# A change to a kernel

A Trainium2 kernel in raw Bass. Each change is traced through the code before it is run; then its result is given, and at the end why.

## The inputs

From the reference program:

~~~python
kernel_name = 'mk_audio_tower_d1_tok_audfeat1024_r4_9bf7d6'
~~~

The reference program's inputs, by name, type and shape:

~~~text
x: float32 [16, 256, 256]
L0_tok_W: float32 [512, 256]
L0_tok_b: float32 [256]
L0_attn_Wq: float32 [1024, 256]
L0_attn_Wk: float32 [1024, 256]
L0_attn_Wv: float32 [1024, 256]
L0_attn_Wo: float32 [256, 1024]
L0_attn_bo: float32 [256]
L0_ffn_router_w: float32 [256, 8]
L0_ffn_w1: float32 [8, 256, 256]
L0_ffn_w2: float32 [8, 256, 256]
L0_ffn_shared_gate_up: float32 [256, 512]
L0_ffn_shared_down: float32 [256, 256]
L0_ffn_shared_gate_w: float32 [256, 1]
~~~

## The kernel

This version passes the check below. Parts that the changes do not touch are left out, as marked.

~~~python
from contextlib import ExitStack
import concourse.bass as bass
from concourse import mybir
P = 128
B, N, D = 16, 256, 256
DC = D // P
HEADS, DH = 16, 64
INNER = HEADS * DH
PAIRS = HEADS // 2
GROUPS = B // 2
GT = 4
GR = GT * P
E, F = 8, 256
FC = F // P
UNITS = 2 * PAIRS
SCALE = DH ** -0.5
EPS_LN, EPS_SM = 1e-5, 1e-10
ROWS = B * N
TOP = 2
SHIFT = 7
# ... lines 21 to 27 stand in the diff
ACT = mybir.ActivationFunctionType
F32 = mybir.dt.float32
F32R = mybir.dt.float32r
BF16 = mybir.dt.bfloat16
U32 = mybir.dt.uint32
AX_X = mybir.AxisListType.X
def f32(ap):
    return ap.bitcast(F32)
def three(pe, out, wh, wl, xh, xl, start, stop):
    pe.matmul(out, wl, xh, start=start, stop=False, skip_group_check=True)
    pe.matmul(out, wh, xl, start=False, stop=False, skip_group_check=True)
    return pe.matmul(out, wh, xh, start=False, stop=stop, skip_group_check=True)
def build(nc, x, tok_w, tok_b, wq, wk, wv, wo, bo, router_w, w1, w2, gate_up, down, gate_w, out):
    x_rows = x.rearrange("b (h p) d -> p (b h) d", p=P)
    with ExitStack() as ctx:
        resid = ctx.enter_context(nc.sbuf_tensor("resid", [P, B * N // P, D], F32))
        ident = ctx.enter_context(nc.sbuf_tensor("ident", [P, P], F32))
        half_neg = ctx.enter_context(nc.sbuf_tensor("half_neg", [P, GT], F32))
        shares = ctx.enter_context(nc.sbuf_tensor("shares", [P, B * N // P, TOP + 1], F32))
        tile_expert = ctx.enter_context(nc.sbuf_tensor("tile_expert", [1, TILES // HALF], U32))
        tile_in = ctx.enter_context(nc.sbuf_tensor("tile_in", [1, TILES], U32))
        z_dram = nc.dram_tensor("z_rows", (GROUPS, P, GT, D), F32).ap()
        x_slots = nc.dram_tensor("expert_in_rows", (E * CAP + SPARE * P, XW), F32).ap()
        y_rows = nc.dram_tensor("expert_out_rows", (ROWS * TOP + (E + SPARE) * P, D), F32).ap()
        z = ctx.enter_context(nc.sbuf_tensor("z", [P, GT, D], F32))
        norm_sems = [ctx.enter_context(nc.semaphore(n)) for n in ("bn_stats", "mean_var_ready", "var_eps_ready",
                                                                  "rstd_ready", "z_ready")]
        with ExitStack() as weights:
            qkv_parts = [weights.enter_context(nc.sbuf_tensor(n, [P, DC, INNER], F32R))
                         for n in ("wq_hi", "wq_lo", "wk_hi", "wk_lo", "wv_hi", "wv_lo")]
            wo_parts = [weights.enter_context(nc.sbuf_tensor(n, [P, PAIRS, D], F32R))
# ... lines 59 to 63 left out
        expert_phase(nc, w1, w2, gate_up, down, out, resid, z, ident, shares,
                     (tile_expert, tile_in), z_dram, x_slots, y_rows)
def token_phase(nc, x, x_rows, tok_w, tok_b, wq, wk, wv, wo, resid, z, norm_sems, ident, half_neg,
                qkv_parts, wo_parts):
    with ExitStack() as ctx:
        def sb(name, shape, dt=F32):
            return ctx.enter_context(nc.sbuf_tensor(name, shape, dt))
        def sem(name):
            return ctx.enter_context(nc.semaphore(name))
        xin = [sb(f"xin{i}", [P, GT, D]) for i in range(2)]
        xT_hi, xT_lo = (sb(n, [P, DC, GR], F32R) for n in ("xT_hi", "xT_lo"))
        hT = sb("hT", [P, DC, GR])
        raw = [sb(f"raw_{n}", [P, INNER // P, D]) for n in "qkv"]
        raw_o = sb("raw_o", [P, DC, INNER])
        tokw = sb("tokw", [P, 2 * DC, D])
        tokw_hi, tokw_lo = (sb(n, [P, DC, D], F32R) for n in ("tokw_hi", "tokw_lo"))
        ro = sb("ro", [B, D])
# ... lines 81 to 104 left out
        for w in range(3):
            for c in range(DC):
                for half in range(2):
                    src = [(raw[w][:, 4 * half + r, c * P:(c + 1) * P]) for r in range(4)]
                    dst = [qkv_parts[2 * w + k][:, c, 512 * half:512 * half + 512] for k in range(2)]
# ... lines 110 to 129 left out
        def _(pool):
# ... lines 131 to 136 left out
            pool.tensor_scalar(var_eps[:], mean_var[:, :, 1], EPS_LN, None, ALU.add).then_inc(s_var, 1)
# ... lines 138 to 147 left out
        def _(pe):
# ... lines 149 to 185 left out
            def rows(g):
# ... lines 187 to 191 left out
                for j in range(2):
                    for t in range(2):
                        for c in range(DC):
                            o = t * D + c * P
                            m = pe.transpose(h_ps[j][:, o:o + P], hT[:, c, (2 * j + t) * P:(2 * j + t + 1) * P], ident[:])
                    m.then_inc(s_h, 1)
            for g in range(GROUPS):
                group(g, g == GROUPS - 1)
                weights(g)
                rows(g)
# ... lines 202 to 233 left out
        def _(dve):
# ... lines 235 to 240 left out
            for e in range(DC):
                m = dve.tensor_scalar(rbias[:, e, :], h_ps[1][:, e * B:(e + 1) * B], bcol[:, e:e + 1], None, ALU.add)
# ... lines 243 to 248 left out
            for g in range(GROUPS):
                if g + 1 < GROUPS:
                    x_lo(g + 1)
                for j in range(per_group):
# ... lines 253 to 256 left out
                    dve.scalar_tensor_tensor(out=lo, in0=src, scalar=banks[n][3], in1=f32(hi), op0=ALU.mult,
# ... lines 258 to 267 left out
                elif g == GT + 1:
                    dve.wait_ge(s_rstd, 1)
                    for t in range(GT):
                        dve.tensor_scalar(z[:, t, :], resid[:, t, :], mean_var[:, t, 0:1], rstd[:, t:t + 1],
                                          ALU.subtract, ALU.mult).then_inc(s_z, 1)
def attention_phase(nc, bo, router_w, gate_w, resid, z, norm_sems, ident, half_neg, qkv_parts, wo_parts, shares,
# ... lines 274 to 277 left out
    with ExitStack() as ctx:
        def sb(name, shape, dt=F32):
            return ctx.enter_context(nc.sbuf_tensor(name, shape, dt))
        def bank(name):
            return ctx.enter_context(nc.psum_tensor(name, [P, 512], F32))
        def sem(name):
            return ctx.enter_context(nc.semaphore(name))
        bo_row = sb("bo_row", [P, D])
        zT_hi, zT_lo = (sb(n, [P, DC, GR], F32R) for n in ("zT_hi", "zT_lo"))
        qk = [[[sb(f"{n}_{part}{i}", [P, GR], F32R) for part in ("hi", "lo")] for n in "qk"] for i in range(2)]
        v = [sb(f"v{i}", [P, GT, 2 * P]) for i in range(2)]
        prob = [sb(f"prob{i}", [P, 2, 2, N]) for i in range(2)]
        probT = [sb(f"probT{i}", [P, 2, 2, N]) for i in range(2)]
        oT_hi, oT_lo = (sb(n, [P, PAIRS, GR], F32R) for n in ("oT_hi", "oT_lo"))
        nmax = [sb(f"nmax{i}", [P, 4]) for i in range(2)]
        rsum = [sb(f"rsum{i}", [P, 4]) for i in range(2)]
        rsum_eps = sb("rsum_eps", [P, 4])
        rinv = [sb(f"rinv{i}", [P, 4]) for i in range(2)]
        stats = sb("stats", [P, GT, 6])
        mean_var = sb("mean_var", [P, GT, 2])
        var_eps = sb("var_eps", [P, GT])
        rstd = sb("rstd", [P, GT])
        stats2, mean_var2 = sb("stats2", [P, GT, 6]), sb("mean_var2", [P, GT, 2])
        var_eps2, rstd2 = sb("var_eps2", [P, GT]), sb("rstd2", [P, GT])
        s_ps = [bank(f"s_ps{h}") for h in range(2)]
        pT_ps = [bank(f"pT_ps{h}") for h in range(2)]
        o_ps = bank("o_ps")
        proj_ps = [bank(f"proj_ps{j}") for j in range(2)]
# ... lines 306 to 314 stand in the diff
        logitsT = sb("logitsT", [P, GR])
        logits = sb("logits", [P, GT, E + 1])
        row_nmax = sb("row_nmax", [P, GT])
        expo = sb("expo", [P, GT, E + 1])
        esum = sb("esum", [P, GT])
        einv = sb("einv", [P, GT])
        gate_den = sb("gate_den", [P, GT, 1])
        probs = sb("probs", [P, GT, E])
        top = sb("top", [P, GT, 8])
        top_at = sb("top_at", [P, GT, 8], U32)
        top_f = sb("top_f", [P, GT, 8])
        hot = sb("hot", [P, TOP, GT, E])
        taken = sb("taken", [P, GT, E], BF16)
        before = sb("before", [P, P], BF16)
        ones = sb("ones", [P, P], BF16)
        run = sb("run", [P, GT + 1, E])
        ranks = sb("ranks", [P, 2, GT, E])
        first_exp = sb("first_exp", [P, 1])
        place = sb("place", [P, GT, E])
        picked = sb("picked", [P, TOP, GT, E])
        slot_f = sb("slot_f", [P, GT, TOP])
        slot_now = sb("slot_now", [P, GT, TOP], U32)
        iota_u = sb("iota_u", [P, E], U32)
        iota = sb("iota", [P, E])
        dest_u = sb("dest_u", [P, GT], U32)
        fill = sb("fill", [1, E], U32)
        tiles_u = sb("tiles_u", [P, E], U32)
# ... lines 342 to 355 stand in the diff
        s_before0 = sem("before_set")
        s_st2, s_mv2, s_var2, s_rstd2, s_z2 = (sem("row_stats"), sem("row_mean_var"), sem("row_var_eps"),
                                               sem("row_rstd"), sem("z2_ready"))
        s_zt2, s_zh2, s_zl2 = sem("z2T_in_psum"), sem("z2T_hi_ready"), sem("z2T_lo_ready")
# ... lines 360 to 366 stand in the diff
        s_mask = sem("masked_key_zeroed")
        s_S, s_max, s_exp = sem("scores"), sem("neg_max"), sem("exps")
        s_sum, s_rinv, s_nA, s_nB, s_nB1 = sem("sum_eps"), sem("sum_inverse"), sem("normal_A"), sem("normal_B0"), sem("normal_B1")
        s_T, s_pA, s_pB = sem("transposed"), sem("probT_A"), sem("probT_B")
        s_o, s_oh, s_ol = sem("o_in_psum"), sem("oT_hi_ready"), sem("oT_lo_ready")
        s_qk, s_qkh, s_qkl = sem("qk_in_psum"), sem("qk_hi_ready"), sem("qk_lo_ready")
        s_v, s_ve = sem("v_in_psum"), sem("v_ready")
        s_zt, s_zh, s_zl = sem("zT_in_psum"), sem("zT_hi2"), sem("zT_lo2")
        s_st, s_mv, s_var, s_rstd, s_z = norm_sems
        s_bias = sem("bo_added")
        s_wo, s_woe = sem("out_rows_in_psum"), sem("out_rows_added")
        s_go, s_pgo = sem("vector_wait_met"), sem("pool_wait_met")
        FREE_P = 4
        FREE_B = 1
# ... lines 381 to 390 stand in the diff
                pad(eng, x_slots[bass.ds(at, P), :], e)
        block = ctx.enter_context(nc.Block())
        @block.sync
        def _(sp):
            sp.dma_start(bo_row[:], bo.rearrange("(a d) -> a d", a=1).broadcast_to([P, D])).then_inc(s_bo, 16)
            sp.wait_ge(s_r_zero, 1)
# ... lines 397 to 403 stand in the diff
            with sp.Fori(0, GROUPS - 1) as r:
# ... lines 405 to 412 stand in the diff
            fill_up(sp, range(0, E, 2))
            sp.wait_ge(s_zst, 16 * GROUPS)
            sp.wait_ge(s_fill, 32 * (E + SPARE))
        @block.tensor
        def _(pe):
            pe.sem_inc(s_T, FREE_P)
            def transpose_z(g, free):
                pe.wait_ge(s_z, GT * g + GT)
                for c in range(DC):
                    if free:
                        pe.wait_ge(s_qkl, UNITS * g - 1 + c)
                    for t in range(GT):
# ... lines 425 to 433 left out
            def project_v(g, j):
                t, cols = j % 4, slice((j // 4) * 2 * P, (j // 4 + 1) * 2 * P)
                rows = slice(t * P, (t + 1) * P)
                for c in range(DC):
                    m = three(pe, v_ps[:, 0:2 * P], zT_hi[:, c, rows], zT_lo[:, c, rows], wv_hi[:, c, cols],
                              wv_lo[:, c, cols], c == 0, c == DC - 1)
                m.then_inc(s_v, 1)
            def scores(g, i, free):
# ... lines 442 to 447 left out
                for qt in range(2):
                    rows = slice(b * N + qt * P, b * N + (qt + 1) * P)
                    for n, (a, k) in enumerate(((q_lo, k_hi), (q_hi, k_lo), (q_hi, k_hi))):
                        for h in range(2):
                            part = slice(h * DH, (h + 1) * DH)
                            m = pe.matmul(s_ps[h][:, qt * N:(qt + 1) * N], a[part, rows], k[part, keys],
# ... lines 454 to 468 left out
            def values(g, i):
# ... lines 470 to 475 left out
                for kt in range(2):
                    for h in range(2):
                        col = (pair % 2) * P + h * DH
                        m = pe.matmul(o_ps[h * DH:(h + 1) * DH, 0:N], vt[:, 2 * b + kt, col:col + DH],
                                      probT[u_par(i)][:, h, kt, :], start=kt == 0, stop=kt == 1)
                m.then_inc(s_o, 1)
            def output_rows(g, last):
                for j in range(2):
                    pe.wait_ge(s_ol, UNITS * g + UNITS - 1 + j + FREE_B)
                    pe.wait_ge(s_qkl, UNITS * g + UNITS + (-1 if last else 3) + j)
                    for t in (2 * j, 2 * j + 1):
                        rows = slice(t * P, (t + 1) * P)
                        for pair in range(PAIRS):
                            m = three(pe, proj_ps[j][:, (t % 2) * D:(t % 2 + 1) * D], oT_hi[:, pair, rows],
                                      oT_lo[:, pair, rows], wo_hi[:, pair, :], wo_lo[:, pair, :],
                                      pair == 0, pair == PAIRS - 1)
                    m.then_inc(s_wo, 1)
            def router_step(g, i):
                r, ps = g - 1, proj_ps[(i + 1) % 2]
                if i in (3, 4):
                    c = i - 3
                    if c == 0:
                        pe.wait_ge(s_z2, GT * r + GT)
                    idle_bank(g, i)
                    for t in range(GT):
                        m = pe.transpose(ps[:, t * P:(t + 1) * P], z2[:, t, c * P:(c + 1) * P], ident[:])
                    m.then_inc(s_zt2, 1)
                elif i == 5:
# ... lines 504 to 509 left out
                elif i == 6:
# ... lines 511 to 515 left out
                elif i == 10:
# ... lines 517 to 524 left out
            def router_bank_read(g, i):
# ... lines 526 to 528 left out
                elif i == 6:
                    pe.wait_ge(s_lgs, r + 1)
                elif i == 7:
                    pe.wait_ge(s_lr, r + 1)
                elif i == 11:
                    pe.wait_ge(s_rank_read, r + 1)
            def group(g, first, last):
                for i in range(UNITS):
# ... lines 537 to 541 left out
                    elif not last:
# ... lines 543 to 582 left out
            pe.wait_ge(s_r, 2)
            with pe.Fori(1, GROUPS - 1) as g:
# ... lines 585 to 592 left out
        def _(act):
            act.sem_inc(s_pA, FREE_B)
# ... lines 595 to 620 left out
            def probT_a(g, i):
                act.wait_ge(s_T, 2 * (UNITS * g + i) + 1 + FREE_P)
                act.activation(probT[u_par(i)][:, 0, :, :], pT_ps[0][:].rearrange("p (k q) -> p k q", k=2),
# ... lines 624 to 627 left out
            def router_step(g, i):
# ... lines 629 to 632 left out
                elif i == 5:
                    act.wait_ge(s_lg, 2 * r + 1)
                    act.activation(logitsT[:], ps[:], ACT.Copy).then_inc(s_lgs, 1)
                elif i == 7:
# ... lines 637 to 675 left out
            act.activation(r_hi[:], r_pad[:], ACT.Copy).then_inc(s_r, 1)
            group(0, True, False)
            with act.Fori(1, GROUPS - 1) as g:
# ... lines 679 to 684 left out
        def _(dve):
            dve.sem_inc(s_pB, FREE_B)
            dve.sem_inc(s_ol, FREE_B)
            dve.sem_inc(s_woe, FREE_W)
            for i in range(2):
                dve.memset(prob[i][:, :, :, 0:1], 0.0).then_inc(s_mask, 1)
            def layernorm_stats(g, t):
                dve.bn_stats(stats[:, t, :], resid[:, GT * g + t, :]).then_inc(s_st, 1)
                dve.wait_ge(s_st, GT * g + t + 1)
                dve.sem_inc(s_go, 1)
                dve.bn_aggr(mean_var[:, t, :], stats[:, t, :]).then_inc(s_mv, 1)
            def layernorm_apply(g, t):
                dve.wait_ge(s_rstd, g + 1)
                dve.tensor_scalar(z[:, t, :], resid[:, GT * g + t, :], mean_var[:, t, 0:1], rstd[:, t:t + 1],
                                  ALU.subtract, ALU.mult).then_inc(s_z, 1)
            def maxima(g, i, h):
                dve.wait_ge(s_S, 2 * (UNITS * g + i) + h + 1)
                dve.tensor_reduce(nmax[u_par(i)][:, 2 * h:2 * h + 2],
                                  s_ps[h][:].rearrange("p (q k) -> p q k", q=2)[:, :, 1:N], AX_X, ALU.max,
# ... lines 704 to 712 left out
            def normalise_a(g, i):
                u, k = UNITS * g + i, u_par(i)
                dve.wait_ge(s_exp, 2 * u + 2)
                dve.tensor_scalar(rsum_eps[:], rsum[k][:], EPS_SM, None, ALU.add).then_inc(s_sum, 1)
# ... lines 717 to 719 left out
                for qt in range(2):
                    m = dve.tensor_scalar(prob[k][:, 0, qt, 1:N], prob[k][:, 0, qt, 1:N], rinv[k][:, qt:qt + 1], None,
                                          ALU.mult)
                m.then_inc(s_nA, 1)
            def probT_b(g, i):
                dve.wait_ge(s_T, 2 * (UNITS * g + i) + 2 + FREE_P)
                dve.tensor_copy(probT[u_par(i)][:, 1, :, :],
# ... lines 727 to 732 left out
            def add_rows(g):
                dve.wait_ge(s_bias, GT * g + GT)
                for j in range(2):
                    rows = resid[:, bass.ds(GT * g + 2 * j, 2), :]
                    dve.wait_ge(s_wo, 2 * g + j + 1)
                    dve.tensor_tensor(rows, proj_ps[j][:].rearrange("p (t d) -> p t d", t=2), rows,
                                      ALU.add).then_inc(s_woe, 1)
            def after(ins, sem, steps, r, n):
                ins.then_inc(sem, 1)
                dve.wait_ge(sem, steps * r + n)
                if not isinstance(r, int):
                    dve.sem_inc(s_go, 1)
            def probabilities(r):
                dve.wait_ge(s_ex, r + 1)
                dve.tensor_scalar(gate_den[:], expo[:, :, E:E + 1], 1.0, None, ALU.add)
                after(dve.reciprocal(einv[:], esum[:]), s_chain, CHOICE_STEPS, r, 1)
                for t in range(GT):
                    m = dve.tensor_scalar(probs[:, t, :], expo[:, t, 0:E], einv[:, t:t + 1], None, ALU.mult)
# ... lines 751 to 754 left out
            def best_two(r):
# ... lines 756 to 758 left out
                here = bass.ds(GT * r, GT)
                dve.tensor_copy(shares[:, here, 0:TOP], top[:, :, 0:TOP])
                dve.reciprocal(shares[:, here, TOP:TOP + 1], gate_den[:])
                dve.wait_ge(s_chain, CHOICE_STEPS * r + 4)
                after(dve.tensor_copy(top_f[:], top_at[:]), s_chain, CHOICE_STEPS, r, 5)
            def one_hot(r):
                for n in range(TOP):
# ... lines 766 to 768 left out
                dve.tensor_tensor(taken[:], hot[:, 0], hot[:, 1], ALU.add).then_inc(s_taken, 1)
            def places(r):
                after(dve.tensor_copy(run[:, 0, :], run[:, GT, :]), s_chain2, PLACE_STEPS, r, 1)
                dve.wait_ge(s_rank_read, r + 1)
                for t in range(GT):
                    after(dve.tensor_tensor(run[:, t + 1, :], ranks[:, 1, t, :], run[:, t, :], ALU.add),
                          s_chain2, PLACE_STEPS, r, t + 2)
                dve.tensor_tensor(place[:], ranks[:, 0], run[:, 0:GT, :], ALU.add).then_inc(s_placed, 1)
            def row_slots(r):
                dve.wait_ge(s_placed, r + 1)
                for n in range(TOP):
                    m = dve.tensor_tensor(picked[:, n], hot[:, n], place[:], ALU.mult)
                after(m, s_chain2, PLACE_STEPS, r, GT + 2)
                for n in range(TOP):
                    m = dve.tensor_reduce(slot_f[:, :, n], picked[:, n], AX_X, ALU.add)
                after(m, s_chain2, PLACE_STEPS, r, GT + 3)
                dve.tensor_copy(slot_now[:], slot_f[:]).then_inc(s_slot, 1)
            def router_banks(g, i):
# ... lines 787 to 791 left out
                elif i == 7:
# ... lines 793 to 795 left out
                    dve.tensor_reduce(row_nmax[:], logits[:, :, 0:E], AX_X, ALU.max, negate=True).then_inc(s_nm, 1)
                elif i == 11:
                    dve.wait_ge(s_rank, r + 1)
                    dve.tensor_copy(ranks[:].rearrange("p a t e -> p (a t e)"), ps[:, 0:2 * GT * E]).then_inc(s_rank_read, 1)
            def router_rows(g, i):
                r = g - 1
                if i in (0, 1):
# ... lines 803 to 805 left out
                    for t in (2 * i, 2 * i + 1):
                        dve.wait_ge(s_st2, GT * r + t + 1)
                        dve.sem_inc(s_go, 1)
                        dve.bn_aggr(mean_var2[:, t, :], stats2[:, t, :]).then_inc(s_mv2, 1)
                elif i == 2:
                    dve.wait_ge(s_z2_free, r + 1)
                    dve.wait_ge(s_rstd2, r + 1)
                    for t in range(GT):
                        dve.tensor_scalar(z2[:, t, 0:D], resid[:, GT * r + t, :], mean_var2[:, t, 0:1], rstd2[:, t:t + 1],
                                          ALU.subtract, ALU.mult).then_inc(s_z2, 1)
                elif 8 <= i < 13:
                    (probabilities, best_two, one_hot, places, row_slots)[i - 8](r)
            def tables():
                step = [0]
                def done(ins):
                    step[0] += 1
                    ins.then_inc(s_table, 1)
                    dve.wait_ge(s_table, step[0])
                dve.tensor_copy(fill[:], run[0:1, GT, :]).then_inc(s_tail, 1)
                done(dve.scalar_tensor_tensor(out=tiles_f[:], in0=iota[:], scalar=-float(CAP), in1=run[:, GT, :],
                                              op0=ALU.mult, op1=ALU.add))
                done(dve.tensor_scalar(tiles_u[:], tiles_f[:], float(P - 1), None, ALU.add))
# ... lines 828 to 852 stand in the diff
                dve.tensor_tensor(tile_expert[:, 1:], words[:, 1:], before_half, ALU.add)
            def group(g, first, last, stats_ahead):
                for i in range(UNITS):
                    nxt = (g, i + 1) if i + 1 < UNITS else (g + 1, 0)
                    has_next = i + 1 < UNITS or not last
                    tile = (g + (i + 4) // UNITS, (i + 4) % UNITS)
                    has_tile = i + 4 < UNITS or not last
                    if i == UNITS - 4 and not last:
                        z_lo(g + 1)
                    if has_next:
                        maxima(*nxt, 0)
                    if not first:
                        router_banks(g, i)
                    if has_next:
                        maxima(*nxt, 1)
                    probT_b(g, i)
                    if not first:
                        router_rows(g, i)
                    if not last and 3 <= i < 3 + GT:
                        layernorm_apply(g + 1, i - 3)
                    if stats_ahead and i >= UNITS - GT:
                        layernorm_stats(g + 2, i - (UNITS - GT))
                    if has_next:
                        normalise_a(*nxt)
                    if has_tile:
                        qk_lo(*tile)
# ... lines 879 to 886 stand in the diff
            for j in range(4):
                qk_lo(0, j)
                if j == 1:
                    maxima(0, 0, 0)
                    maxima(0, 0, 1)
                    normalise_a(0, 0)
            dve.wait_ge(s_r, 1)
# ... lines 894 to 900 stand in the diff
            group(0, True, False, True)
            with dve.Fori(1, GROUPS - 2) as g:
                group(g, False, False, True)
            group(GROUPS - 2, False, False, False)
            group(GROUPS - 1, False, True, False)
            for i in range(UNITS):
                router_banks(GROUPS, i)
                router_rows(GROUPS, i)
            tables()
        @block.gpsimd
        def _(pool):
# ... lines 912 to 922 stand in the diff
            pool.affine_select(out=before[:], in_=ones[:], compare_op=ALU.is_gt, fill=0.0, base=0, pattern=[[1, P]],
                               channel_multiplier=-1).then_inc(s_before0, 1)
            def layernorm_rstd(g):
                pool.wait_ge(s_mv, GT * g + GT)
                pool.sem_inc(s_pgo, 1)
                pool.tensor_scalar(var_eps[:], mean_var[:, :, 1], EPS_LN, None, ALU.add).then_inc(s_var, 1)
                pool.wait_ge(s_var, g + 1)
                pool.tensor_tensor(rstd[:], var_eps[:], half_neg[:], ALU.pow).then_inc(s_rstd, 1)
            def add_bias(g, t):
                pool.wait_ge(s_z, GT * g + t + 1)
                rows = resid[:, GT * g + t, :]
                pool.tensor_tensor(rows, rows, bo_row[:], ALU.add).then_inc(s_bias, 1)
            def normalise_b(g, i):
                k = u_par(i)
                pool.wait_ge(s_rinv, UNITS * g + i + 1)
                pool.sem_inc(s_pgo, 1)
                pool.tensor_scalar(prob[k][:, 1, 0, 1:N], prob[k][:, 1, 0, 1:N], rinv[k][:, 2:3], None,
                                   ALU.mult).then_inc(s_nB, 1)
            def router_step(g, i):
                r = g - 1
                if i == 1:
                    pool.wait_ge(s_mv2, GT * r + GT)
                    pool.sem_inc(s_pgo, 1)
# ... lines 946 to 969 stand in the diff
                        normalise_b(g, i + 1)
                    elif not last:
                        normalise_b(g + 1, 0)
                    if not first:
                        router_step(g, i)
                    if i == 0 and not last:
                        layernorm_rstd(g + 1)
                    if 9 <= i < 9 + GT and not last:
                        add_bias(g + 1, i - 9)
            pool.wait_ge(s_bo, 16)
            normalise_b(0, 0)
            for t in range(GT):
                add_bias(0, t)
            group(0, True, False)
            with pool.Fori(1, GROUPS - 1) as g:
                group(g, False, False)
# ... lines 986 to 993 stand in the diff
                 y_rows):
    tile_expert, tile_in = tile_tables
    UNROLL = 2 * HALF
    TURNS = TILES // UNROLL
# ... lines 998 to 1003 stand in the diff
        def bank(name):
            return ctx.enter_context(nc.psum_tensor(name, [P, 512], F32))
        def sem(name):
            return ctx.enter_context(nc.semaphore(name))
        up_space = sb("up_space", [P, DC * E * F])
        raw_up = up_space[:].rearrange("p (c e f) -> p c e f", c=DC, e=E)
        back = [up_space[:, k * GT * TOP * D:(k + 1) * GT * TOP * D].rearrange("p (t k d) -> p t k d", t=GT, k=TOP)
                for k in range(2)]
        raw_down = sb("raw_down", [P, FC, E, D])
        raw_gu, raw_sd = sb("raw_gu", [P, DC, 2 * F]), sb("raw_sd", [P, FC, D])
        up_hi, up_lo = (sb(n, [P, DC, E, F], F32R) for n in ("up_hi", "up_lo"))
        dn_hi, dn_lo = (sb(n, [P, FC, E, D], F32R) for n in ("dn_hi", "dn_lo"))
        gu_hi, gu_lo = (sb(n, [P, DC, 2 * F], F32R) for n in ("gu_hi", "gu_lo"))
        sd_hi, sd_lo = (sb(n, [P, FC, D], F32R) for n in ("sd_hi", "sd_lo"))
        xg = [sb(f"xg{k}", [P, XW]) for k in range(BUFS)]
# ... lines 1019 to 1022 left out
        yg = [sb(f"yg{k}", [P, D]) for k in range(UNROLL)]
        zT_hi, zT_lo = (sb(n, [P, DC, GR], F32R) for n in ("z3T_hi", "z3T_lo"))
        h_full = sb("h_full", [P, FC, GR])
        h_hi, h_lo = (sb(n, [P, FC, GR], F32R) for n in ("h_hi", "h_lo"))
# ... lines 1027 to 1033 left out
        s_raw_gu = sem("shared_in")
        s_w_hi, s_w, s_half, s_gu_w = sem("expert_hi"), sem("expert_split"), sem("expert_hi_by_pool"), sem("shared_split")
        s_x_in = [sem(f"xg{k}_in") for k in range(BUFS)]
# ... lines 1037 to 1045 left out
        s_rows, s_all, s_out = sem("shared_rows_in_psum"), sem("rows_complete"), sem("out_stored")
# ... lines 1047 to 1050 left out
        s_pgo = sem("pool_wait_met2")
        def load_expert(eng, e):
            eng.dma_start(raw_up[:, :, e, :], w1[e].rearrange("(c p) f -> p c f", p=P)).then_inc(s_raw[e], 16)
            eng.dma_start(raw_down[:, :, e, :], w2[e].rearrange("(c p) d -> p c d", p=P)).then_inc(s_raw[e], 16)
        def uses(r, k):
            return USES * r + k // BUFS
        block = ctx.enter_context(nc.Block())
        @block.sync
        def _(sp):
            def load(r, k, first):
                n = UNROLL * r + k
                if not first:
                    sp.wait_ge(s_xT, n - BUFS + 1)
                    sp.wait_ge(s_at, n - BUFS + 1)
                at = sp.value_load(tile_in[0:1, bass.ds(n, 1)], min_val=0, max_val=E * CAP + (SPARE - 1) * P)
                sp.dma_start(xg[k % BUFS][:], x_slots[bass.ds(at, P), :]).then_inc(s_x_in[k % BUFS], 16)
            def load_back(g, k):
                sp.dma_start(back[k].rearrange("p t k d -> p (t k d)"),
                             y_rows[bass.ds(TOP * GR * g, TOP * GR), :].rearrange("(p s) d -> p (s d)", s=TOP * GT)
                             ).then_inc(s_back[k], 16)
# ... lines 1071 to 1091 stand in the diff
            for k in range(UNROLL):
                sp.wait_ge(s_st[k], 16 * TURNS)
            for k in range(2):
                load_back(k, k)
            with sp.Fori(0, GROUPS // 2 - 1) as h:
                for k in range(2):
                    sp.wait_ge(s_used, 2 * GT * h + GT * k + GT)
                    load_back(2 * h + k + 2, k)
# ... lines 1100 to 1106 stand in the diff
                pe.wait_ge(s_x_in[k % BUFS], 16 * (uses(r, k) + 1))
                for c in range(DC):
                    m = pe.transpose(xT_ps[k % 2][:, c * P:(c + 1) * P], xg[k % BUFS][:, c * P:(c + 1) * P], ident[:])
                m.then_inc(s_xT, 1)
            def experts_of(r, half):
                word = pe.value_load(tile_expert[0:1, bass.ds(2 * r + half, 1)], min_val=0, max_val=E ** (HALF + 2) - 1)
                e = {HALF * half + k: (word >> (BITS * (k + 1))) & (E - 1) for k in range(-1, HALF + 1)}
                pe.wait_ge(s_w, e[HALF * half + HALF] + 1)
                return e
            def up(r, k, e):
                n = UNROLL * r + k
                pe.wait_ge(s_xl, n + 1)
                for c in range(DC):
                    cols = slice(c * P, (c + 1) * P)
                    m = three(pe, hg_ps[k % 2][:, 0:F], xgT_hi[k % 2][:, cols], xgT_lo[k % 2][:, cols],
                              up_hi[:, c, bass.ds(e, 1), :], up_lo[:, c, bass.ds(e, 1), :], c == 0, c == DC - 1)
# ... lines 1123 to 1129 left out
            def down_rows(r, k, e):
                n = UNROLL * r + k
                pe.wait_ge(s_hl, n + 1)
                for c in range(FC):
                    cols = slice(c * P, (c + 1) * P)
                    m = three(pe, y_ps[k % 2][:, 0:D], hgT_hi[k % 2][:, cols], hgT_lo[k % 2][:, cols],
                              dn_hi[:, c, bass.ds(e, 1), :], dn_lo[:, c, bass.ds(e, 1), :], c == 0, c == FC - 1)
                m.then_inc(s_y, 1)
            def turn(r, first, last):
                e = experts_of(r, 0)
                for k in range(UNROLL):
# ... lines 1141 to 1147 left out
                    if k == HALF - 1:
# ... lines 1149 to 1154 left out
            with pe.Fori(1, TURNS - 1) as r:
                turn(r, False, False)
            last_expert = turn(TURNS - 1, False, True)
# ... lines 1158 to 1174 left out
            def shared_rows(g, first):
                pe.wait_ge(s_hlo, FC * g + FC)
                for half in range(2):
                    if not first:
                        pe.wait_ge(s_all, GT * (g - 1) + 2 * half + 2)
                    for t in (2 * half, 2 * half + 1):
                        rows = slice(t * P, (t + 1) * P)
                        for c in range(FC):
                            m = three(pe, y_ps[half][:, (t % 2) * D:(t % 2 + 1) * D], h_hi[:, c, rows], h_lo[:, c, rows],
                                      sd_hi[:, c, :], sd_lo[:, c, :], c == 0, c == FC - 1)
                    m.then_inc(s_rows, 1)
            pe.wait_ge(s_xl, TILES)
            transpose_z(0)
            down_rows(TURNS - 1, UNROLL - 1, last_expert)
# ... lines 1189 to 1193 left out
            pe.wait_ge(s_yc, TILES)
            shared_rows(0, True)
            with pe.Fori(2, GROUPS - 1) as g:
# ... lines 1197 to 1203 left out
        def _(act):
# ... lines 1205 to 1233 left out
            for e in range(BY_POOL):
                load_expert(act, e)
# ... lines 1236 to 1242 left out
            with act.Fori(1, TURNS - 1) as r:
                turn(r, False, False)
            turn(TURNS - 1, False, True)
# ... lines 1246 to 1261 left out
            def scale_first(g, k, at):
                act.activation(share_first[:], shares[:, bass.ds(GT * g, GT), 0:1], ACT.Copy).then_inc(s_share1, 1)
# ... lines 1264 to 1268 left out
            def group(g, first, next_z, load_z):
# ... lines 1270 to 1272 left out
                if load_z:
                    act.dma_start(z[:], z_dram[bass.ds(g + 2, 1)].rearrange("a p t d -> p (a t) d")).then_inc(s_z_in, 16)
# ... lines 1275 to 1278 left out
            with act.Fori(0, GROUPS // 2 - 2) as h:
# ... lines 1280 to 1290 left out
        def _(dve):
# ... lines 1292 to 1296 left out
            def x_lo(r, k):
# ... lines 1298 to 1303 left out
                dve.tensor_copy(y_at[k][:], xg[k % BUFS][:, D:D + 1]).then_inc(s_at, 1)
# ... lines 1305 to 1309 left out
            def y_copy(r, k):
                n = UNROLL * r + k
                dve.wait_ge(s_y, n + 1)
                dve.tensor_copy(yg[k][:], y_ps[k % 2][:, 0:D]).then_inc(s_yc, 1)
# ... lines 1314 to 1325 left out
            with dve.Fori(1, TURNS - 1) as r:
                turn(r, False, False)
            turn(TURNS - 1, False, True)
            y_copy(TURNS - 1, UNROLL - 1)
# ... lines 1330 to 1333 left out
            def product(g, c):
                dve.wait_ge(s_silu, FC * g + c + 1)
                dve.wait_ge(s_gu, 2 * FC * g + 2 * c + 2)
                dve.tensor_tensor(h_full[:, c, :], up_ps[c][:], h_full[:, c, :], ALU.mult).then_inc(s_prod, 1)
            def add_second(g, k):
                dve.tensor_copy(share_now[:], shares[:, bass.ds(GT * g, GT), 1:TOP]).then_inc(s_share, 1)
                dve.wait_ge(s_share, g + 1)
                for t in range(GT):
                    rows = resid[:, GT * g + t, :]
                    dve.wait_ge(s_first, GT * g + t + 1)
                    dve.scalar_tensor_tensor(out=rows, in0=back[k][:, t, 1, :], scalar=share_now[:, t, :], in1=rows,
                                             op0=ALU.mult, op1=ALU.add).then_inc(s_used, 1)
            def add_shared(g):
                dve.tensor_copy(gate_now[:], shares[:, bass.ds(GT * g, GT), TOP:TOP + 1]).then_inc(s_gate, 1)
                dve.wait_ge(s_gate, g + 1)
                for half in range(2):
                    dve.wait_ge(s_rows, 2 * g + half + 1)
                    dve.wait_ge(s_used, GT * g + 2 * half + 2)
                    for t in (2 * half, 2 * half + 1):
                        rows = resid[:, GT * g + t, :]
                        dve.scalar_tensor_tensor(out=rows, in0=y_ps[half][:, (t % 2) * D:(t % 2 + 1) * D],
                                                 scalar=gate_now[:, t, :], in1=rows, op0=ALU.mult,
                                                 op1=ALU.add).then_inc(s_all, 1)
# ... lines 1357 to 1366 left out
            with dve.Fori(0, GROUPS // 2 - 1) as h:
# ... lines 1368 to 1373 left out
        def _(pool):
# ... lines 1375 to 1382 left out
            def split_expert(e):
                pool.wait_ge(s_raw[e], 32)
                if e == BY_POOL:
                    pool.wait_ge(s_w, BY_POOL)
                split(e - BY_POOL, [(raw_up[:, :, e, :], up_hi[:, :, e, :], up_lo[:, :, e, :]),
                                    (raw_down[:, :, e, :], dn_hi[:, :, e, :], dn_lo[:, :, e, :])], s_w)
            def split_shared():
                pool.wait_ge(s_raw_gu, 32)
                split(E - BY_POOL, [(raw_gu[:], gu_hi[:], gu_lo[:]), (raw_sd[:], sd_hi[:], sd_lo[:])], s_gu_w)
            def scatter(r, k):
# ... lines 1393 to 1395 left out
                pool.sem_inc(s_pgo, 1)
                pool.indirect_dma_start(y_rows, bass.IndirectOffsetOnAxis(ap=y_at[k][:, 0:1], axis=0), yg[k][:], None
# ... lines 1398 to 1407 left out
            with pool.Fori(2, TURNS) as r:
# ... lines 1409 to 1414 left out
            def add_first(g, k):
                for t in range(GT):
                    rows = resid[:, GT * g + t, :]
                    pool.wait_ge(s_scaled, GT * g + t + 1)
                    pool.tensor_tensor(rows, rows, back[k][:, t, 0, :], ALU.add).then_inc(s_first, 1)
            shared_lo(0)
            with pool.Fori(0, GROUPS // 2 - 1) as h:
# ... lines 1422 to 1430 left out
_OUT = ((B, N - 1, D), "float32")
# ... lines 1432 to 1446 left out
~~~

## The check

Each version is built for the chip and then run in the instruction-level simulator with its race detector on. The run must end, and the outputs must be finite and agree with the reference within bounds. A version can fail by a data race, a semaphore race, a deadlock, NaN or inf, wrong values, a read of memory that it has not written, or a refusal by the build. The simulator fills memory that was never written with NaN and refuses most reads of bytes that still belong to an earlier tile.

## Change 1, to the kernel above

~~~diff
--- before.py
+++ after.py
@@ -21,7 +21,7 @@
 HALF = 6
 BITS = 3
 CAP = ROWS + P
-XW = D + 8
+XW = D + 4
 TILES = -(-(TOP * ROWS // P + E - 1) // (2 * HALF)) * 2 * HALF
 SPARE = TILES - TOP * ROWS // P
 ALU = mybir.AluOpType
@@ -306,9 +306,9 @@
         v_ps = bank("v_ps")
         r_pad = sb("r_pad", [P, DC, P])
         r_hi, r_lo = (sb(n, [P, DC, P], F32R) for n in ("r_hi", "r_lo"))
-        z2 = sb("z2", [P, GT, XW])
+        z2_twice = sb("z2", [P, TOP, GT, XW])
+        z2 = z2_twice[:, 0]
         dest = sb("dest", [P, GT])
-        pad_x = sb("pad_x", [P, D])
         pad_u, pad_at = sb("pad_u", [P, E + SPARE, XW - D], U32), sb("pad_at", [P, E + SPARE, XW - D])
         skips = sb("skips", [P, E])
         z2T_hi, z2T_lo = (sb(n, [P, DC, GR], F32R) for n in ("z2T_hi", "z2T_lo"))
@@ -342,14 +342,13 @@
         tiles_f = sb("tiles_f", [P, E])
         ends = sb("ends", [1, E])
         turn_u = sb("turn_u", [1, TILES + HALF], U32)
-        turn_f = sb("turn_f", [1, TILES + HALF])
-        place_value = sb("place_value", [1, TILES // HALF, HALF])
-        words = sb("words", [1, TILES // HALF])
+        turn_f = r_pad[0:1, 0, 0:TILES + HALF]
+        place_value = r_pad[0:1, 1, 0:TILES].rearrange("a (w k) -> a w k", k=HALF)
+        words = r_pad[0:1, 1, TILES:TILES + TILES // HALF]
         past, past_rows = (v[i][0:1].rearrange("a t d -> a (t d)")[:, 0:E * (TILES + HALF)].rearrange("a (e t) -> a e t", e=E)
                            for i in range(2))
-        table_e = sb("table_e", [1, TILES + HALF])
-        table_r = sb("table_r", [1, TILES + HALF])
-        rows_f = sb("rows_f", [1, TILES + HALF])
+        table_e, table_r, rows_f = (probT[0][0:1, 0, n, 0:TILES + HALF] if n < 2 else probT[0][0:1, 1, 0, 0:TILES + HALF]
+                                    for n in range(3))
         s_bo = sem("bo_in")
         s_r_zero, s_r_in, s_r = sem("router_padded"), sem("router_in"), sem("r_hi_then_r_lo_ready")
         s_iotas, s_consts = sem("iotas"), sem("router_constants")
@@ -360,7 +359,7 @@
         s_lg, s_lgs, s_lr = sem("logitsT_then_logits_in_psum"), sem("logitsT_ready"), sem("logits_ready")
         s_nm, s_ex, s_chain, s_chain2 = sem("row_max"), sem("row_exps"), sem("router_step"), sem("place_step")
         s_taken, s_rank, s_rank_read, s_slot = sem("taken_ready"), sem("ranks_in_psum"), sem("ranks_read"), sem("slots_ready")
-        s_scat = [sem(f"rows{t}_scattered") for t in range(GT)]
+        s_scat = sem("rows_scattered")
         s_zst, s_z2_free, s_tail, s_table = sem("z_stored"), sem("z2_free"), sem("fill_ready"), sem("table_step")
         s_dest, s_marked = sem("dest_ready"), sem("rows_marked")
         s_fill, s_placed = sem("fill_stored"), sem("places_ready")
@@ -381,10 +380,11 @@
         FREE_W = 2
         CHOICE_STEPS, PLACE_STEPS = 6, GT + 3
         def pad(eng, rows, n):
-            eng.dma_start(rows[:, 0:D], pad_x[:]).then_inc(s_fill, 16)
+            eng.dma_start(rows[:, 0:D], bo_row[:]).then_inc(s_fill, 16)
             eng.dma_start(rows[:, D:], pad_at[:, n, :]).then_inc(s_fill, 16)
         def fill_up(eng, experts):
-            eng.wait_ge(s_iotas, 5)
+            eng.wait_ge(s_iotas, 4)
+            eng.wait_ge(s_bo, 16)
             eng.wait_ge(s_tail, 1)
             for e in experts:
                 at = eng.value_load(fill[0:1, e:e + 1], min_val=e * CAP, max_val=e * CAP + ROWS)
@@ -397,7 +397,8 @@
             sp.dma_start(r_pad[:, :, 0:E], router_w.rearrange("(c p) e -> p c e", p=P)).then_inc(s_r_in, 16)
             sp.dma_start(r_pad[:, :, E:E + 1], gate_w.rearrange("(c p) e -> p c e", p=P),
                          allow_slow_non_contiguous=True).then_inc(s_r_in, 16)
-            sp.wait_ge(s_iotas, 5)
+            sp.wait_ge(s_iotas, 4)
+            sp.wait_ge(s_bo, 16)
             for n in range(SPARE):
                 pad(sp, x_slots[E * CAP + n * P:E * CAP + (n + 1) * P, :], E + n)
             sp.sem_inc(s_z2_free, 1)
@@ -405,8 +406,7 @@
                 sp.wait_ge(s_z2, GT * r + GT)
                 sp.dma_start(z_dram[bass.ds(r, 1)].rearrange("a p t d -> p (a t) d"), z2[:, :, 0:D]).then_inc(s_zst, 16)
                 sp.wait_ge(s_zst, 16 * r + 16)
-                for t in range(GT):
-                    sp.wait_ge(s_scat[t], 16 * TOP * r + 16 * TOP)
+                sp.wait_ge(s_scat, 16 * GT * TOP * (r + 1))
                 sp.sem_inc(s_z2_free, 1)
             sp.wait_ge(s_z2, GT * GROUPS)
             sp.dma_start(z_dram[GROUPS - 1], z2[:, :, 0:D]).then_inc(s_zst, 16)
@@ -828,25 +828,25 @@
                 done(dve.tensor_scalar(tiles_u[:], tiles_u[:], SHIFT, None, ALU.logical_shift_right))
                 done(dve.tensor_copy(tiles_f[:], tiles_u[:]))
                 dve.tensor_scalar(skips[:], tiles_f[:], -float(P), float(CAP), ALU.mult, ALU.add)
-                dve.tensor_scalar(rows_f[:], turn_f[:], float(P), None, ALU.mult)
+                dve.tensor_scalar(rows_f, turn_f, float(P), None, ALU.mult)
                 done(dve.tensor_copy(ends[:, 0:1], tiles_f[0:1, 0:1]))
                 for e in range(1, E):
                     done(dve.tensor_tensor(ends[:, e:e + 1], ends[:, e - 1:e], tiles_f[0:1, e:e + 1], ALU.add))
                 for e in range(E):
-                    dve.tensor_scalar(past[:, e, :], turn_f[:], ends[:, e:e + 1], None, ALU.is_ge)
-                    m = dve.tensor_scalar(past_rows[:, e, :], turn_f[:], ends[:, e:e + 1], skips[0:1, e:e + 1],
+                    dve.tensor_scalar(past[:, e, :], turn_f, ends[:, e:e + 1], None, ALU.is_ge)
+                    m = dve.tensor_scalar(past_rows[:, e, :], turn_f, ends[:, e:e + 1], skips[0:1, e:e + 1],
                                           ALU.is_ge, ALU.mult)
                 done(m)
-                dve.tensor_reduce(table_e[:], past.rearrange("a e t -> a t e"), AX_X, ALU.add)
-                done(dve.tensor_reduce(table_r[:], past_rows.rearrange("a e t -> a t e"), AX_X, ALU.add))
-                dve.tensor_scalar(table_e[:], table_e[:], float(E - 1), None, ALU.min)
-                done(dve.tensor_tensor(table_r[:], table_r[:], rows_f[:], ALU.add))
+                dve.tensor_reduce(table_e, past.rearrange("a e t -> a t e"), AX_X, ALU.add)
+                done(dve.tensor_reduce(table_r, past_rows.rearrange("a e t -> a t e"), AX_X, ALU.add))
+                dve.tensor_scalar(table_e, table_e, float(E - 1), None, ALU.min)
+                done(dve.tensor_tensor(table_r, table_r, rows_f, ALU.add))
                 dve.tensor_copy(tile_in[:], table_r[:, 0:TILES])
                 done(dve.tensor_tensor(past_rows[:, 0, 0:TILES], table_e[:, 0:TILES],
-                                       place_value[:].rearrange("a w k -> a (w k)"), ALU.mult))
-                done(dve.tensor_reduce(words[:], past_rows[:, 0, 0:TILES].rearrange("a (w k) -> a w k", k=HALF), AX_X, ALU.add))
+                                       place_value.rearrange("a w k -> a (w k)"), ALU.mult))
+                done(dve.tensor_reduce(words, past_rows[:, 0, 0:TILES].rearrange("a (w k) -> a w k", k=HALF), AX_X, ALU.add))
                 behind = table_e[:, HALF:].rearrange("a (w k) -> a w k", k=HALF)
-                done(dve.scalar_tensor_tensor(out=words[:], in0=behind[:, :, 0], scalar=float(E ** (HALF + 1)), in1=words[:],
+                done(dve.scalar_tensor_tensor(out=words, in0=behind[:, :, 0], scalar=float(E ** (HALF + 1)), in1=words,
                                               op0=ALU.mult, op1=ALU.add))
                 before_half = table_e[:, 0:TILES - HALF].rearrange("a (w k) -> a w k", k=HALF)[:, :, HALF - 1]
                 dve.tensor_copy(tile_expert[:, 0:1], words[:, 0:1])
@@ -879,8 +879,6 @@
                     o_lo(g, i)
                 add_rows(g)
             dve.memset(ones[:], 1.0).then_inc(s_consts, 1)
-            for k in range(HALF):
-                dve.memset(place_value[:, :, k:k + 1], float(E ** (k + 1)))
             for t in range(2):
                 layernorm_stats(1, t)
             z_lo(0)
@@ -894,7 +892,10 @@
             dve.tensor_tensor(r_lo[:], r_pad[:], f32(r_hi[:]), ALU.subtract).then_inc(s_r, 1)
             dve.wait_ge(s_iotas, 2)
             dve.tensor_copy(iota[:], iota_u[:])
-            dve.tensor_copy(turn_f[:], turn_u[:])
+            dve.wait_ge(s_r, 2)
+            dve.tensor_copy(turn_f, turn_u[:])
+            for k in range(HALF):
+                dve.memset(place_value[:, :, k:k + 1], float(E ** (k + 1)))
             dve.tensor_scalar(run[:, GT, :], iota_u[:], float(CAP), None, ALU.mult)
             for t in range(2, GT):
                 layernorm_stats(1, t)
@@ -912,11 +913,10 @@
             pool.memset(r_pad[:], 0.0).then_inc(s_r_zero, 1)
             pool.iota(iota_u[:], pattern=[[1, E]], base=0, channel_multiplier=0).then_inc(s_iotas, 1)
             pool.iota(turn_u[:], pattern=[[1, TILES + HALF]], base=0, channel_multiplier=0).then_inc(s_iotas, 1)
-            pool.memset(z2[:, :, D:], 0.0)
-            pool.memset(pad_x[:], 0.0).then_inc(s_iotas, 1)
+            pool.memset(z2_twice[:, :, :, D:], 0.0)
             pool.iota(pad_u[:], pattern=[[P, E + SPARE], [0, XW - D]], base=ROWS * TOP, channel_multiplier=1)
             pool.iota(dest_u[:], pattern=[[TOP, GT]], base=0, channel_multiplier=TOP * GT).then_inc(s_iotas, 1)
-            pool.wait_ge(s_iotas, 4)
+            pool.wait_ge(s_iotas, 3)
             pool.tensor_scalar(dest[:], dest_u[:], float(-TOP * GR), None, ALU.add)
             pool.tensor_copy(pad_at[:], pad_u[:]).then_inc(s_iotas, 1)
             pool.wait_ge(s_consts, 1)
@@ -946,24 +946,25 @@
                     pool.tensor_scalar(var_eps2[:], mean_var2[:, :, 1], EPS_LN, None, ALU.add).then_inc(s_var2, 1)
                     pool.wait_ge(s_var2, r + 1)
                     pool.tensor_tensor(rstd2[:], var_eps2[:], half_neg[:], ALU.pow).then_inc(s_rstd2, 1)
+                elif i == 4:
+                    pool.tensor_scalar(dest[:], dest[:], float(TOP * GR), None, ALU.add).then_inc(s_dest, 1)
+                    pool.wait_ge(s_dest, r + 1)
+                    pool.sem_inc(s_pgo, 1)
+                    for n in range(TOP):
+                        m = pool.tensor_scalar(z2_twice[:, n, :, D], dest[:], float(n), None, ALU.add)
+                    pool.wait_ge(s_z2, GT * r + GT)
+                    pool.sem_inc(s_pgo, 1)
+                    pool.tensor_copy(z2_twice[:, 1, :, 0:D], z2[:, :, 0:D]).then_inc(s_marked, 1)
                 elif i >= UNITS - GT:
-                    n, half = divmod(i - (UNITS - GT), 2)
-                    if i == UNITS - GT:
-                        pool.tensor_scalar(dest[:], dest[:], float(TOP * GR), None, ALU.add).then_inc(s_dest, 1)
+                    t = i - (UNITS - GT)
+                    if t == 0:
+                        pool.wait_ge(s_marked, r + 1)
                         pool.wait_ge(s_slot, r + 1)
                         pool.sem_inc(s_pgo, 1)
-                        pool.wait_ge(s_dest, r + 1)
-                    for t in (2 * half, 2 * half + 1):
-                        if n > 0:
-                            pool.wait_ge(s_scat[t], 16 * TOP * r + 16)
-                        pool.sem_inc(s_pgo, 1)
-                        pool.tensor_scalar(z2[:, t, D:D + 1], dest[:, t:t + 1], float(n), None,
-                                           ALU.add).then_inc(s_marked, 1)
-                        pool.wait_ge(s_marked, TOP * GT * r + GT * n + t + 1)
-                        pool.sem_inc(s_pgo, 1)
+                    for n in range(TOP):
                         pool.indirect_dma_start(
                             x_slots, bass.IndirectOffsetOnAxis(ap=slot_now[:, t, n:n + 1], axis=0),
-                            z2[:, t, :], None).then_inc(s_scat[t], 16)
+                            z2_twice[:, n, t, :], None).then_inc(s_scat, 16)
             def group(g, first, last):
                 for i in range(UNITS):
                     if i + 1 < UNITS:
@@ -986,8 +987,7 @@
             group(GROUPS - 1, False, True)
             for i in range(UNITS):
                 router_step(GROUPS, i)
-            for t in range(GT):
-                pool.wait_ge(s_scat[t], 16 * TOP * GROUPS)
+            pool.wait_ge(s_scat, 16 * GROUPS * GT * TOP)
 def u_par(i):
     return i % 2
 def expert_phase(nc, w1, w2, gate_up, down, out, resid, z, ident, shares, tile_tables, z_dram, x_slots,
@@ -998,6 +998,7 @@
     BUFS = 6
     USES = UNROLL // BUFS
     BY_POOL = 2
+    HEAD = 16
     with ExitStack() as ctx:
         def sb(name, shape, dt=F32):
             return ctx.enter_context(nc.sbuf_tensor(name, shape, dt))
@@ -1071,21 +1072,27 @@
             def store_group(g):
                 sp.wait_ge(s_all, GT * g + GT)
                 rows = resid[:, bass.ds(GT * g, GT), :].rearrange("p (b h) d -> p b h d", h=2)
-                sp.dma_start(out[bass.ds(2 * g, 2), 0:P - 1, :].rearrange("b p d -> p b d"),
-                             rows[1:P, :, 0, :]).then_inc(s_out, 16)
+                sp.dma_start(out[bass.ds(2 * g, 2), HEAD - 1:P - 1, :].rearrange("b p d -> p b d"),
+                             rows[HEAD:P, :, 0, :]).then_inc(s_out, 16)
+                sp.dma_start(out[bass.ds(2 * g, 2), 0:HEAD - 1, :].rearrange("b p d -> p b d"),
+                             rows[1:HEAD, :, 0, :]).then_inc(s_out, 16)
                 sp.dma_start(out[bass.ds(2 * g, 2), P - 1:N - 1, :].rearrange("b p d -> p b d"),
                              rows[:, :, 1, :]).then_inc(s_out, 16)
             for k in range(BUFS):
                 load(0, k, True)
-            for e in range(BY_POOL, E):
-                load_expert(sp, e)
-            sp.dma_start(raw_gu[:], gate_up.rearrange("(c p) f -> p c f", p=P)).then_inc(s_raw_gu, 16)
-            sp.dma_start(raw_sd[:], down.rearrange("(c p) d -> p c d", p=P)).then_inc(s_raw_gu, 16)
             def turn(r, last):
                 for k in range(UNROLL):
                     if k + BUFS < UNROLL or not last:
                         load(r + (k + BUFS) // UNROLL, (k + BUFS) % UNROLL, False)
-            with sp.Fori(0, TURNS - 1) as r:
+            for e in range(BY_POOL, 4):
+                load_expert(sp, e)
+            for k in range(UNROLL):
+                load((k + BUFS) // UNROLL, (k + BUFS) % UNROLL, False)
+                if k < E - 4:
+                    load_expert(sp, 4 + k)
+            sp.dma_start(raw_gu[:], gate_up.rearrange("(c p) f -> p c f", p=P)).then_inc(s_raw_gu, 16)
+            sp.dma_start(raw_sd[:], down.rearrange("(c p) d -> p c d", p=P)).then_inc(s_raw_gu, 16)
+            with sp.Fori(1, TURNS - 1) as r:
                 turn(r, False)
             sp.dma_start(z[:], z_dram[0]).then_inc(s_z_in, 16)
             turn(TURNS - 1, True)
@@ -1100,7 +1107,7 @@
                     store_group(2 * h + k)
             store_group(GROUPS - 2)
             store_group(GROUPS - 1)
-            sp.wait_ge(s_out, 32 * GROUPS)
+            sp.wait_ge(s_out, 48 * GROUPS)
         @block.tensor
         def _(pe):
             def transpose_x(r, k):
~~~

### Trace

1. The diff, in order.
 - `XW` goes from 264 to 260, so `x_slots`, `xg`, `pad_u` and `pad_at` narrow.
 - `z2` becomes copy 0 of `z2_twice` [P, 2, 4, 260]; `pad_x` is dropped.
 - `turn_f`, `place_value` and `words` move into `r_pad`; the three table rows move into `probT[0]`.
 - The four `s_scat` semaphores become one.
 - `pad` reads `bo_row`; `s_iotas` counts drop by one and waits on `s_bo` are added.
 - SP waits for `16 * GT * TOP * (r + 1)` on `s_scat`.
 - `tables` uses the new views; the `place_value` memsets move after `s_r`.
 - Pool marks both copies at i == 4 and scatters one t per step at i = 12 to 15.
 - The expert phase splits the first store at `HEAD = 16`, reorders the SP loads and waits for `48 * GROUPS`.

2. Constants. `ROWS` is 4096, so `TOP * ROWS // P` is 64. `TILES` is ceil(71/12)*12 = 72 and `SPARE` is 8. `turn_f` takes 78 of the 128 columns of `r_pad[0:1, 0]`. `place_value` takes columns 0 to 71 of row 1 and `words` 72 to 83. These are disjoint and fit. SBUF: `z2` grows by 4096 bytes per partition; `pad_x` frees 1024, the pads 512 and the small rows 1584. Net growth is near 1 KiB and the total cannot be formed.

3. Does `turn_f` overwrite `r_pad` while the router split still reads it? ACT reads `r_pad` for `r_hi` with its increment of `s_r`; DVE reads it for `r_lo` with the second. `dve.wait_ge(s_r, 2)` precedes the copy and the memsets, so both reads are complete. PE uses the split parts. `turn_u` is covered by `wait_ge(s_iotas, 2)`.

4. Table rows in `probT[0]`: columns 0 to 77 of three different 256-wide rows, disjoint. `tables()` runs after DVE has evacuated every unit's output, hence after PE's `values` reads of unit 14 of group 15. The first writes are `rows_f` and the two reduces, before any read, and each dependent step follows a `done`.

5. `s_iotas`: increments now come from `iota_u`, `turn_u`, `dest_u` and `pad_at`, four in all. Pool waits for 3 before using `dest_u` and `pad_u`; SP waits for 4. `bo_row` is complete at `s_bo` 16, and its contents are finite. The counts agree.

6. Shared `s_scat`. Per r there are 8 scatters of 16, so 128. SP waits for 128 at r = 0, 256 at r = 1 and 1920 at r = 14; Pool waits for 2048 at the end. These are full totals, and round r+1's scatters come after `s_slot`, whose DVE chain passes the `s_z2_free` wait. The Trainium skill warns that two DMAs sharing one semaphore make partial counts meaningless; no partial count is waited on here.

7. Pool's i == 4 step writes `z2_twice[:, n, :, D]` after waiting only for `s_dest`; the wait on `s_z2` comes after it. Earlier scatters read `z2_twice[:, n, t, :]`, column D included. Are the scatters of r-1 complete by then? In `group(g)`, Pool runs `normalise_b(g, 5)` before `router_step(g, 4)`, which waits for `s_rinv` at `UNITS * g + 6`. That inverse belongs to `normalise_a(g, 5)`, issued by DVE in iteration 4, after iteration 2's `dve.wait_ge(s_z2_free, r + 1)`. SP raises `s_z2_free` after its `s_scat` wait. So for g = 2, r = 1, the value 2 of `s_z2_free` stands for scatter count 128, and the write is ordered. The line incrementing `s_rinv` is left out; its name and place in `normalise_a` indicate the DVE. At g = 1 no earlier scatter exists.

8. The tail differs: `for i in range(UNITS): router_step(GROUPS, i)` has no `normalise_b`. Take r = 15. The previous trip, `group(15)`, issued the eight scatters of r = 14 at i = 12 to 15. Pool then does i = 1: it waits for `s_mv2` at 64 and `s_var2` at 16. Then i = 4: it adds to `dest`, waits for `s_dest` at 16, and writes column D of both copies.
 - What does `s_mv2` 64 imply? DVE posts it in `router_rows(16, 1)`, one step before `router_rows(16, 2)` waits for `s_z2_free` at 16. The printed part of steps 0 and 1 waits only for `s_st2`; lines 803 to 805 are left out and feed `stats2`.
 - Only SP's loop waits for `s_scat`, at 1920 for r = 14, and its release is consumed by DVE at i = 2. Nothing printed carries it to Pool before the column write.
 - Does the Pool queue order it? The Trainium skill's DMA page says the ordering available to an author is the completion semaphore; issuing a scatter does not finish its read of SBUF.
 So `pool.tensor_scalar(z2_twice[:, n, :, D], ...)` for r = 15 and the scatter reads for r = 14 are unordered. The following `pool.wait_ge(s_z2, GT * r + GT)` would have carried the order, but it comes after the writes. In the removed block the column write stood behind `s_slot`, which follows DVE's step 2; that cover is gone.

9. The copy into `z2_twice[:, 1, :, 0:D]` comes after `s_z2`, so it is ordered behind `s_z2_free`. `s_marked` at r+1 guards the first scatter, and in-order Pool completion covers the mark writes. `slot_now` is rewritten at DVE step 12, behind step 2.

10. Expert phase. SP's `load` at k = 0 takes tile 6 and waits for `s_xT` 1; k = 3 needs `s_xT` 4 and then brings expert 7. With near-even routing an expert has about 8 tiles, so PE's early waits name experts below 4, already loaded. At k = 11, tile 17 needs `s_xT` 12, reachable in turn 0 with twelve `yg` slots. No cycle appears in the printed lines. Each `store_group` makes three stores, 48, matching `48 * GROUPS`; rows 15 to 126 and 0 to 14 cover `out` without overlap.

11. Weighing. The aliases, counts and store split close. The tail marking at r = 15 leaves the column-D writes unordered with the scatters of r = 14. Time spent on the last output rows may separate the two in practice, but the ordering is absent, and a race detector judges ordering. The forecast is a data race on `z2_twice` near the end of the attention phase; values would come second.

Verdict before the run: it fails with a data race (chance of passing: 24 in 100).

### Result

The version failed with a data race.

~~~text
RaceCondition: Single-core race (core 0)
WRITE(z2) without proper synchronization with prior op READ(z2) that updates rows_scattered to 784, but this WRITE only waited on rows_scattered >= 768. The prior op is SDMA packets on SWDGE queue 0 (qPoolDynamic) engines 0,1,2,3,4,5,6,7,8,9,10,11,12,13,14,15 (#48 on engine 0).
Prior Instruction I-7263 :  PL DMACopy out=[dt.float32@expert_in_rows_set:[[260, 34816], [1, 260]]] in=[dt.float32@z2_set:[[2080, 128], [1, 260]], dt.uint32@slot_now_set:[[8, 128], [1, 1]], R[Pool_last_index_7261]] queue=qPoolDynamic mode=Copy oob_is_err=True cce_op=AluOpType.bypass single_packet=False ant_dge_precooked=False  update:S[rows_scattered]+=16
Current Instruction I-7299 :  PL TensorScalarPtr out=[dt.float32@z2_set+256:[[2080, 128], [260, 4]]] in=[dt.float32@dest_set:[[4, 128], [1, 4]], 0] op0=AluOpType.add reverse0=False op1=AluOpType.bypass reverse1=False apply_transpose=False is_tensor_scalar_addr=False is_scalar_tensor_tensor=False is_tensor_tensor_scan=False negate_second_output=False 
~~~

## Trying a fix

Step 8 found this. `GROUPS` is 16 // 2 = 8, so I-7299 is the r = 7 column write in the tail and I-7263 the first scatter of r = 6: 6 * 128 = 768, plus 16 is 784. `s_z2` must be awaited before both marks.

~~~diff
--- before.py
+++ after.py
@@ -951,8 +951,8 @@
                     pool.wait_ge(s_dest, r + 1)
                     pool.sem_inc(s_pgo, 1)
+                    pool.wait_ge(s_z2, GT * r + GT)
+                    pool.sem_inc(s_pgo, 1)
                     for n in range(TOP):
                         m = pool.tensor_scalar(z2_twice[:, n, :, D], dest[:], float(n), None, ALU.add)
-                    pool.wait_ge(s_z2, GT * r + GT)
-                    pool.sem_inc(s_pgo, 1)
                     pool.tensor_copy(z2_twice[:, 1, :, 0:D], z2[:, :, 0:D]).then_inc(s_marked, 1)
                 elif i >= UNITS - GT:
~~~

At r = 7, `s_z2` at 32 follows the DVE wait for `s_z2_free` at 8, which SP raises after `s_scat` reaches 896, so all scatters of r = 6 precede the marks. No count or space changes, and the same wait already stood in this step, so no new cycle arises. The remaining risk is a second fault in the expert phase's reordered loads or in the left-out lines; the aliases look sound. Chance of passing: 80 in 100.

The patched version passed the check.

The pass confirms that awaiting `s_z2` before both column marks closes the reported race, and no second fault showed; the patched version was not run on a chip. The patch cures the fault and adds no wait, only moves one. It gives up marking column D while DVE is still writing `z2`; the split of the marking from the scatters stays. No other printed place shows the same slip.

## Why change 1 failed

The rule, from the message and the DMA page of the Trainium skill: a compute engine may rewrite a buffer that a DMA reads only once it is ordered after the DMA's completion, as by a wait that implies the DMA's full completion count. In the earlier kernel the mark stood behind `s_slot`, which follows DVE's wait for `s_z2_free`.

On a chip the queue gives no such order, and a late read would send a row with the wrong destination. Whether the work between, DVE's row additions and statistics, always outlasts the scatters is not run.

The trace in hindsight. The forecast was right, and step 8 decided it: the column write precedes every wait that covers it. Its numbers use a false `GROUPS` of 16. In step 8 "r = 15" is 7, "`s_mv2` at 64" is 32, "`s_z2_free` at 16" is 8, "1920 for r = 14" is 896 for r = 6. Also in step 8, `group(15)` is `group(7)`, its "eight scatters of r = 14" are those of r = 6, `s_var2` and `s_dest` at 16 are at 8, and `router_rows(16, 1)` and `router_rows(16, 2)` have 8 for 16. In step 6 "1920 at r = 14" is 896 at r = 6 and "2048" is 1024. In step 4 "group 15" is group 7. In step 11 "at r = 15" is 7, and "scatters of r = 14" are those of r = 6. Step 8's "Only SP's loop waits for `s_scat`" is false: Pool waits for it after the tail. Step 10's rows 15 to 126 and 0 to 14 cover only rows 0 to 126 of `out`; the third store covers 127 to 254. Steps 4, 7 and 8 lean on left-out lines. The known 768 may come from the `s_slot` wait in `group(7)`, so it does not prove step 7's in-loop order; that the message names the tail and no earlier trip agrees with it.

To carry over. When an engine's write to a DMA's source is moved earlier in a step, look for a wait before it that implies the completion of the earlier DMAs that read it, and check the peeled tail separately, where waits from other work in the loop are missing.
